# A change to a kernel

A Trainium2 kernel in raw Bass. Each change is traced through the code before it is run; then its result is given, and at the end why.

## The inputs

From the reference program:

~~~python
kernel_name = 'mk_flamingo_gated_d2_seqx_r8_b98d10'
~~~

The reference program's inputs, by name, type and shape:

~~~text
x: float32 [32, 128, 128]
ctx_1024: float32 [32, 128, 128]
g_xattn: float32 [2]
g_ffn: float32 [2]
L0_xattn_Wq: float32 [128, 128]
L0_xattn_bq: float32 [128]
L0_xattn_Wk: float32 [128, 128]
L0_xattn_bk: float32 [128]
L0_xattn_Wv: float32 [128, 128]
L0_xattn_bv: float32 [128]
L0_xattn_Wo: float32 [128, 128]
L0_xattn_bo: float32 [128]
L0_ffn_ln_scale: float32 [128]
L0_ffn_ln_bias: float32 [128]
L0_ffn_attn_w: float32 [128, 128]
L0_ffn_attn_b: float32 [128]
L0_ffn_gate_w: float32 [8, 128]
L0_ffn_w1: float32 [8, 128, 512]
L0_ffn_b1: float32 [8, 512]
L0_ffn_w2: float32 [8, 512, 128]
L0_ffn_b2: float32 [8, 128]
L0_ffn_next_w: float32 [128, 128]
L0_ffn_next_b: float32 [128]
L1_xattn_Wq: float32 [128, 1024]
L1_xattn_Wk: float32 [128, 1024]
L1_xattn_Wv: float32 [128, 1024]
L1_xattn_Wo: float32 [1024, 128]
L1_xattn_bo: float32 [128]
L1_ffn_router_w: float32 [8, 128]
L1_ffn_gate_w: float32 [8, 352, 128]
L1_ffn_up_w: float32 [8, 352, 128]
L1_ffn_down_w: float32 [8, 128, 352]
~~~

## The kernel

This version passes the check below. Parts that the changes do not touch are left out, as marked.

~~~python
from contextlib import ExitStack
import numpy as np
import concourse.bass as bass
from concourse import mybir
ALU = mybir.AluOpType
ACT = mybir.ActivationFunctionType
F32 = mybir.dt.float32
F16 = mybir.dt.float16
BF16 = mybir.dt.bfloat16
I32 = mybir.dt.int32
AX = mybir.AxisListType
P = 128
B = 32
PAIRS = B // 2
# ... lines 15 to 18 left out
E = 8
H0 = 4
# ... lines 21 to 34 left out
def both_products(nc, out, pairs, start=True, stop=True):
    last = None
    for n, (lhsT, rhs) in enumerate(pairs):
        last = nc.tensor.matmul(out, lhsT, rhs, start=start and n == 0, stop=stop and n == len(pairs) - 1,
                                skip_group_check=True)
    return last
class Setup:
    pass
def prepare(nc, ctx, normed, raw, A, k):
    def sb(name, shape, dt=F32):
        return ctx.enter_context(nc.sbuf_tensor(name, shape, dt))
    k.x_sb = sb("x_sb", [P, B + AHEAD, ROW])
    k.ctx_sb = sb("ctx_sb", [P, B + 3, P])
    k.cT = sb("cT", [P, 2, B + 2, P], F16)
    k.cT_hi, k.cT_lo = k.cT[:, 0], k.cT[:, 1]
    k.ident = sb("ident", [P, P])
# ... lines 51 to 53 left out
    k.stack_sel = sb("stack_sel", [P, 4, H, 4, D0], F16)
    k.w0T_hi = sb("w0T_hi", [P, 3, P], F16)
    k.w0T_lo = sb("w0T_lo", [P, 3, P], F16)
# ... lines 57 to 60 left out
    k.attn_wT = sb("attn_wT", [P, P])
    k.next_wT = sb("next_wT", [P, P])
    k.ffn_cols = sb("ffn_cols", [P, 4])
    k.b1 = sb("b1", [P, E, H0])
    k.b2 = sb("b2", [P, E])
    k.w1 = sb("w1", [P, E, H0 * P])
    k.w2 = sb("w2", [P, E, H0, P])
    k.M = sb("M", [P, 2, H, P], F16)
    k.M_hi, k.M_lo = k.M[:, 0], k.M[:, 1]
    k.w_hi = sb("w_hi", [P, SPLIT], F16)
    k.w_lo = sb("w_lo", [P, SPLIT], F16)
# ... lines 72 to 83 left out
    k.ffn0_landed = ctx.enter_context(nc.semaphore("ffn0_landed"))
    k.norms = Norms(nc, normed, k)
    k.pick_strip = k.norms.shared[:, 1, 1].rearrange("p u n -> p (u n)").bitcast(BF16).rearrange("p (j n) -> p j n", j=4)
# ... lines 87 to 89 left out
    k.norms.xn = k.w_raw[:, 0:8 * P].rearrange("p (w s u n) -> p w s u n", w=2, s=2, u=2)
# ... lines 91 to 99 left out
    with ExitStack() as tmp:
        def tb(name, shape, dt=F32):
            return tmp.enter_context(nc.sbuf_tensor(name, shape, dt))
        def sem(name):
            return tmp.enter_context(nc.semaphore(name))
# ... lines 105 to 110 left out
        names = "small_landed g_landed tg_ready zeroed const_ready moved_ready split_hi numbered centred".split()
        small_landed, g_landed, tg_ready, zeroed, const_ready, moved_ready, split_hi, numbered, centred = map(sem, names)
        with nc.Block() as block:
# ... lines 114 to 131 left out
            def _(pool):
                nc.gpsimd.memset(k.ident[:, :], 0.0).then_inc(const_ready, 1)
                nc.gpsimd.iota(numbers[:, :], pattern=[[P, B]], base=0, channel_multiplier=1).then_inc(numbered, 1)
                pool.wait_ge(const_ready, 1)
                nc.gpsimd.affine_select(out=k.ident[:, :], in_=k.ident[:, :], compare_op=ALU.not_equal, fill=1.0,
# ... lines 137 to 159 left out
            def _(pe):
                pe.wait_ge(const_ready, 2)
                pe.wait_ge(small_landed, 16 * 7)
                for n in range(6):
                    nc.tensor.transpose(banks[n][:, 0:P], small[:, n, :], k.ident[:, :]).then_inc(moved_ready, 1)
                pe.wait_ge(centred, 3)
                nc.tensor.transpose(banks[6][:, 0:E], router_c[:, :], k.ident[0:E, 0:E]).then_inc(moved_ready, 1)
            @block.vector
            def _(dve):
# ... lines 169 to 184 left out
                nc.vector.tensor_scalar(router_c[:, :], router[:, :], router_bn[:, 6:7], None, ALU.subtract).then_inc(centred, 1)
# ... lines 186 to 188 left out
                for n in range(3):
                    dve.wait_ge(split_hi, n + 1)
                    nc.vector.tensor_tensor(k.w0T_lo[:, n, :], banks[n][:, 0:P], k.w0T_hi[:, n, :], ALU.subtract).then_inc(split_hi, 1)
# ... lines 192 to 194 left out
                nc.vector.tensor_copy(k.attn_wT[:, :], banks[4][:, 0:P]).then_inc(split_hi, 1)
                nc.vector.tensor_copy(k.next_wT[:, :], banks[5][:, 0:P]).then_inc(split_hi, 1)
# ... lines 197 to 213 left out
def load_weights(nc, sp, A, k):
# ... lines 215 to 221 left out
    for n, name in enumerate(("L0_ffn_ln_scale", "L0_ffn_ln_bias", "L0_ffn_attn_b", "L0_ffn_next_b")):
        sp.dma_start(k.ffn_cols[:, n:n + 1], column(A[name])).then_inc(k.ffn0_landed, 16)
        ffn0 += 16
    sp.dma_start(k.w1[:, :, :], A["L0_ffn_w1"].rearrange("e d h -> d e h")).then_inc(k.ffn0_landed, 16)
    sp.dma_start(k.w2[:, :, :, :].rearrange("p e c n -> p (e c) n"),
                 A["L0_ffn_w2"].rearrange("e (c p) n -> p (e c) n", p=P)).then_inc(k.ffn0_landed, 16)
    with nc.allow_non_contiguous_dma(reason="small bias columns"):
        sp.dma_start(k.b1[:, :, :].rearrange("p e c -> p (e c)"),
                     A["L0_ffn_b1"].rearrange("e (c p) -> p (e c)", p=P)).then_inc(k.ffn0_landed, 16)
        sp.dma_start(k.b2[:, :], A["L0_ffn_b2"].rearrange("e p -> p e")).then_inc(k.ffn0_landed, 16)
# ... lines 232 to 238 left out
def load_rows(nc, sp, k, i, landed, before=None):
# ... lines 240 to 247 left out
class Norms:
    def __init__(self, nc, ctx, k):
        def sb(name, shape):
            return ctx.enter_context(nc.sbuf_tensor("n_" + name, shape, F32))
        def sem(name):
            return ctx.enter_context(nc.semaphore("n_" + name))
# ... lines 254 to 261 left out
        self.primed, self.bn_done, self.stats_ready, self.var_ready, self.rstd_ready, self.ready = map(
            sem, "primed bn_done stats_ready var_ready rstd_ready ready".split())
# ... lines 264 to 269 left out
    def statistics(self, dve, g, w, wait=True):
# ... lines 271 to 281 left out
    def deviations(self, pool, g, w, wait=True):
        pool.wait_ge(self.var_ready, 2 * g + 2)
        if wait:
            pool.wait_ge(self.ready, 4 * (g - 1))
        self.nc.gpsimd.tensor_tensor(self.rstd[:, w, :, :], self.var[:, w, :, :], self.half[:, :, :], ALU.pow).then_inc(self.rstd_ready, 1)
    def normalised(self, dve, g, w):
        dve.wait_ge(self.rstd_ready, g + 1)
        for s in range(2):
            for u in range(2):
                self.nc.vector.tensor_scalar(self.xn[:, w, s, u, :], self.x(2 * g + u), self.stats[:, w, u, 0:1], self.rstd[:, w, s, u:u + 1],
                                             ALU.subtract, ALU.mult).then_inc(self.ready, 1)
def normalise(nc, pool, stats, x_b, out, work, s, count):
    nc.gpsimd.tensor_tensor(work[:, 0:1], stats[:, 1:2], work[:, 3:4], ALU.add).then_inc(s, 1)
    nc.gpsimd.tensor_tensor(out, x_b, stats[:, 0:1].broadcast_to([P, P]), ALU.subtract).then_inc(s, 1)
# ... lines 296 to 299 left out
def first_attention(nc, A, k):
# ... lines 301 to 304 left out
    with ExitStack() as ctx:
        def sb(name, shape, dt=F32):
            return ctx.enter_context(nc.sbuf_tensor("l0_" + name, shape, dt))
        def sem(name):
            return ctx.enter_context(nc.semaphore("l0_" + name))
# ... lines 310 to 314 left out
        xn = k.norms.shared[:, 0]
        bias_row = sb("bias_row", [P, P])
        T_hi = sb("T_hi", [P, P], F16)
        T_lo = sb("T_lo", [P, P], F16)
        qk_hi = sb("qk_hi", [P, 2, 2, P], F16)
        qk_lo = sb("qk_lo", [P, 2, 2, P], F16)
        stack = sb("stack", [P, DEEP, 2, 4, P], F16)
        V = sb("V", [P, 2, H, G])
        neg_max = k.norms.shared[:, 1, 0]
# ... lines 324 to 328 left out
        heads_out, headsT = (k.norms.shared[:, 0, w, 1, :] for w in range(2))
# ... lines 330 to 332 left out
        names = ("primed bn_done stats_ready norm_step xn_ready cT_hi_ready cT_ready bias_added T_moved T_hi_ready T_lo_ready qk_done qk_hi_ready "
                 "qk_lo_ready v_done V_ready q_stacked k_stacked stack_q stack_k scored max_ready maxT_moved maxT_ready shifted "
                 "exp_done pv_done sums_ready sums_moved inv_ready heads_ready heads_moved headsT_ready projected x_done tokens_landed w_hi_ready").split()
        (primed, bn_done, stats_ready, norm_step, xn_ready, cT_hi_ready, cT_ready, bias_added, T_moved, T_hi_ready, T_lo_ready, qk_done, qk_hi_ready,
         qk_lo_ready, v_done, V_ready, q_stacked, k_stacked, stack_q, stack_k, scored, max_ready, maxT_moved, maxT_ready, shifted,
         exp_done, pv_done, sums_ready, sums_moved, inv_ready, heads_ready, heads_moved, headsT_ready, projected, x_done, tokens_landed, w_hi_ready) = map(sem, names)
        def row(t, n):
            return t[:, bass.ds(n, 1), 0:P].rearrange("p a n -> p (a n)")
        def every_step(engine, step):
            for n in range(FIRST, DEEP * LOOP[0]):
                step(n, n, lambda ahead, n=n: 0 <= n + ahead < B)
            with engine.Fori(*LOOP) as i:
# ... lines 345 to 350 left out
        def folded_lo(dve, n):
            dve.wait_ge(k.M_hi_ready, n + 1)
            nc.vector.scalar_tensor_tensor(out=k.M_lo[:, there(n), :], in0=k.fold_bank[n][:, :].rearrange("p (h n) -> p h n", h=4), scalar=k.tg[:, 1:2],
                                           in1=k.M_hi[:, there(n), :], op0=ALU.mult, op1=ALU.subtract).then_inc(k.M_lo_ready, 1)
        k.folded_lo = folded_lo
        with nc.Block() as block:
            @block.sync
            def _(sp):
                for n in range(1, LOADS):
                    load_tokens(sp, A, k, n, tokens_landed)
                k.ffn0_total = load_weights(nc, sp, A, k)
# ... lines 362 to 365 left out
            def _(dve):
# ... lines 367 to 383 left out
                def transposed_lo(n):
                    dve.wait_ge(T_hi_ready, n + 1)
                    nc.vector.tensor_tensor(T_lo[:, :], front_bank[:, 0:P], T_hi[:, :], ALU.subtract).then_inc(T_lo_ready, 1)
                def projected_lo(n, s):
                    dve.wait_ge(qk_hi_ready, 2 * n + 2)
                    for m in range(2):
                        nc.vector.scalar_tensor_tensor(out=qk_lo[:, s % 2, m, :], in0=front_bank[:, (2 + m) * P:(3 + m) * P],
                                                       scalar=k.bias0[:, m:m + 1], in1=qk_hi[:, s % 2, m, :],
                                                       op0=ALU.add, op1=ALU.subtract).then_inc(qk_lo_ready, 1)
# ... lines 393 to 416 left out
                def add_to_x(n):
                    dve.wait_ge(projected, n + 1)
                    dve.wait_ge(bias_added, n + 1)
                    nc.vector.tensor_tensor(row(k.x_sb, n), misc_bank[:, 2 * P:3 * P], row(k.x_sb, n), ALU.add).then_inc(x_done, 1)
                def step(n, s, live):
                    if live(3):
                        transposed_lo(n + 3)
                    if live(-3):
                        add_to_x(n - 3)
# ... lines 426 to 445 left out
                    if isinstance(n, int):
                        if n == 0:
                            k.norms.prime()
                        if n in (B - 4, B - 3):
                            dve.wait_ge(k.norms.primed, 2)
                            k.norms.statistics(dve, n - B + 4, n - B + 4, wait=False)
                        if n in (B - 2, B - 1):
                            k.norms.normalised(dve, n - B + 2, n - B + 2)
                        if n in (B - 1, B):
                            k.norms.statistics(dve, n - B + 3, (n - B + 3) % 2)
# ... lines 456 to 459 left out
            def _(pool):
                pool.wait_ge(primed, 7)
                def step(n, s, live):
# ... lines 463 to 466 left out
                    if s + 5 >= 2:
                        pool.wait_ge(T_moved, b - 1)
# ... lines 469 to 471 left out
                    nc.gpsimd.tensor_tensor(row(k.cT_lo, b), row(k.ctx_sb, b), row(k.cT_hi, b), ALU.subtract).then_inc(cT_ready, 1)
# ... lines 473 to 475 left out
                def split(c):
                    some = bass.ds(c * SPLIT_STEP, SPLIT_STEP)
                    nc.gpsimd.tensor_copy(k.w_hi[:, some], k.w_raw[:, some]).then_inc(w_hi_ready, 1)
                    pool.wait_ge(w_hi_ready, c + 1)
                    nc.gpsimd.tensor_tensor(k.w_lo[:, some], k.w_raw[:, some], k.w_hi[:, some], ALU.subtract)
# ... lines 481 to 483 left out
                with pool.Fori(SPLIT_FROM // DEEP, SPLIT_TO // DEEP) as i:
                    for s in range(DEEP):
                        step(DEEP * i + s, DEEP + s, lambda ahead: True)
                        split(DEEP * i + s - SPLIT_FROM)
                pool.wait_ge(k.norms.primed, 2)
                for g in range(4):
                    k.norms.deviations(pool, g, g % 2, wait=g > 1)
            @block.scalar
            def _(act):
# ... lines 493 to 495 left out
                def transposed_hi(n):
                    act.wait_ge(T_moved, n + 1)
                    nc.scalar.activation(T_hi[:, :], front_bank[:, 0:P], ACT.Copy).then_inc(T_hi_ready, 1)
                def projected_hi(n, s):
                    act.wait_ge(qk_done, n + 1)
                    for m in range(2):
                        nc.scalar.activation(qk_hi[:, s % 2, m, :], front_bank[:, (2 + m) * P:(3 + m) * P], ACT.Identity,
                                             bias=k.bias0[:, m:m + 1]).then_inc(qk_hi_ready, 1)
                def stacked(n, s, m, done, ready):
                    act.wait_ge(done, n + 1)
                    nc.scalar.activation(stack[:, s % DEEP, m].rearrange("p j n -> p (j n)"), stack_bank[:, :], ACT.Copy).then_inc(ready, 1)
# ... lines 507 to 509 left out
                def sums_out(n):
                    act.wait_ge(pv_done, n + 1)
                    nc.scalar.activation(sums[:, :], sum_bank[:, :], ACT.Copy).then_inc(sums_ready, 1)
# ... lines 513 to 530 left out
                for n in range(4):
                    act.wait_ge(k.folded, n // 2 + 1)
                    nc.scalar.activation(k.M_hi[:, there(n), :], k.fold_bank[n][:, :].rearrange("p (h n) -> p h n", h=4), ACT.Identity, scale=k.tg[:, 1:2])\
                        .then_inc(k.M_hi_ready, 1)
            @block.tensor
            def _(pe):
                def transpose(n, s):
                    pe.wait_ge(xn_ready, n + 1)
                    if s >= 1:
                        pe.wait_ge(qk_lo_ready, 2 * n)
                    if s >= 4:
                        pe.wait_ge(V_ready, n - 3)
                    nc.tensor.transpose(front_bank[:, 0:P], xn[:, s % 2, 0, :], k.ident[:, :]).then_inc(T_moved, 1)
                def project(n, beside):
# ... lines 545 to 547 left out
                    for m, (hi, lo) in enumerate(((T_hi[:, :], T_lo[:, :]), (row(k.cT_hi, n), row(k.cT_lo, n)))):
                        last = both_products(nc, front_bank[:, (2 + m) * P:(3 + m) * P],
                                             [(v[:, m, :], t) for v, t in ((k.w0T_hi, hi), (k.w0T_lo, hi), (k.w0T_hi, lo))])
                    last.then_inc(qk_done, 1)
                def project_values(n, s, beside):
# ... lines 553 to 557 left out
                    last = both_products(nc, front_bank[:, P:2 * P], [(row(t, n), v[:, 2, :]) for v, t in
                                                                      ((k.w0T_hi, k.cT_hi), (k.w0T_lo, k.cT_hi), (k.w0T_hi, k.cT_lo))])
                    last.then_inc(v_done, 1)
                def stack_up(n, s, m, done):
# ... lines 562 to 565 left out
                    for j in range(4):
                        sel = [k.stack_sel[:, 2 * m + part, 4 * j:4 * j + 4].rearrange("p h c d -> p (h c d)") for part in range(2)]
                        last = both_products(nc, stack_bank[:, j * P:j * P + P], [(sel[0], qk_hi[:, s % 2, m, :]), (sel[1], qk_lo[:, s % 2, m, :])])
                    last.then_inc(done, 1)
                def score_by_query(n, s, unit):
                    if unit == 0:
                        pe.wait_ge(stack_k, n + 1)
                    if s >= 1 or unit:
                        pe.wait_ge(max_ready, R * n + 2 * unit)
                    for j in range(4):
                        for r in (2 * unit, 2 * unit + 1):
# ... lines 577 to 580 left out
                def transpose_maxima(n, s, beside):
                    if not beside:
                        pe.wait_ge(max_ready, R * n + R)
                    if s >= 3:
                        pe.wait_ge(x_done, n - 2)
                    nc.tensor.transpose(misc_bank[:, 0:P], neg_max[:, s % 2, :], k.ident[:, :]).then_inc(maxT_moved, 1)
                def score_by_key(n, s, unit):
                    if unit == 0:
                        pe.wait_ge(maxT_ready, n + 1)
                    pe.wait_ge(exp_done, R * n + R + 2 * unit)
                    for j in range(4):
                        for r in (2 * unit, 2 * unit + 1):
# ... lines 593 to 595 left out
                    for j in range(4):
                        for r in (2 * unit, 2 * unit + 1):
# ... lines 598 to 610 left out
                def transpose_sums(n):
                    pe.wait_ge(sums_ready, n + 1)
                    for j in range(4):
                        last = nc.tensor.transpose(sum_bank[:, j * P:j * P + P], sums[:, j * P:j * P + P], k.ident[:, :])
                    last.then_inc(sums_moved, 1)
                def transpose_heads(n, s, beside):
                    pe.wait_ge(heads_ready, n + 1)
                    if not beside and s >= 1:
                        pe.wait_ge(x_done, n)
                    nc.tensor.transpose(misc_bank[:, P:2 * P], heads_out[:, :], k.ident[:, :]).then_inc(heads_moved, 1)
                def project_heads(n):
                    pe.wait_ge(headsT_ready, n + 1)
                    nc.tensor.matmul(misc_bank[:, 2 * P:3 * P], headsT[:, :], k.wo0[:, :], start=True, stop=True).then_inc(projected, 1)
                def fold(u):
                    for t in range(4):
                        for half in range(2):
                            some = slice(HD1 * half, HD1 * half + HD1)
                            last = nc.tensor.matmul(k.fold_bank[2 * u + half][:, t * P:t * P + P], k.wvT[some, 4 * u + t, :], k.wo1[some, 4 * u + t, :],
                                                    start=True, stop=True, tile_position=(HD1 * half, 0))
                    last.then_inc(k.folded, 1)
                def step(n, s, live):
                    if live(1):
                        score_by_query(n + 1, s + 1, 0)
                    if live(-1):
                        score_by_key(n - 1, s - 1, 1)
                    if live(0):
                        transpose_maxima(n, s, live(1))
                    if live(-2):
                        transpose_sums(n - 2)
                    if isinstance(n, int) and n == B:
                        pe.wait_ge(k.late_landed, 16 * 2)
                        fold(0)
                    if isinstance(n, int) and n == B + 1:
                        fold(1)
                    if live(0):
                        project_values(n, s, live(3))
                    if live(2):
                        stack_up(n + 2, s + 2, 0, q_stacked)
                    if live(3):
                        project(n + 3, live(0))
                    if live(1):
                        score_by_query(n + 1, s + 1, 1)
                    if live(0):
                        score_by_key(n, s, 0)
                    if live(2):
                        stack_up(n + 2, s + 2, 1, k_stacked)
                    if live(-2):
                        transpose_heads(n - 2, s - 2, live(0))
                    if live(-1):
                        weigh(n - 1, s - 1, live(0))
                    if live(4):
                        transpose(n + 4, s + 4)
                    if live(-2):
                        project_heads(n - 2)
                for n in range(WARM_UP):
                    nc.tensor.matmul(sum_bank[:, :], k.pick_half[:, 0, :], k.pick_half[:, 0:4, :].rearrange("p h n -> p (h n)"),
                                     start=True, stop=True)
                every_step(pe, step)
def first_ffn(nc, A, k, norms):
    with ExitStack() as ctx:
        def sb(name, shape, dt=F32):
            return ctx.enter_context(nc.sbuf_tensor("f0_" + name, shape, dt))
        def sem(name):
            return ctx.enter_context(nc.semaphore("f0_" + name))
# ... lines 675 to 688 stand in the diff
            def _(sp):
                for c, (c0, rows) in enumerate(CHUNKS):
                    sp.dma_start(k.downT[0:rows, c, :, :].rearrange("p e n -> p (e n)"), A["L1_ffn_down_w"][c0:c0 + rows, :]).then_inc(k.down_landed, 16)
# ... lines 692 to 698 stand in the diff
                    nc.vector.tensor_copy(znT[:, w, 0, :], t_bank[:, 0:2 * P]).then_inc(T_ready, 1)
                    nc.vector.tensor_scalar(znT[:, w, 1, :], t_bank[:, 2 * P:4 * P], k.ffn_cols[:, 0:1], k.ffn_cols[:, 1:2],
                                            ALU.mult, ALU.add).then_inc(T_ready, 1)
# ... lines 702 to 707 stand in the diff
                    dve.wait_ge(back_done, g + 1)
                    for u in range(2):
                        nc.vector.scalar_tensor_tensor(out=norms.x(2 * g + u), in0=attn_bank[:, (2 + u) * P:(3 + u) * P], scalar=k.tg[:, 2:3],
                                                       in1=norms.x(2 * g + u), op0=ALU.mult, op1=ALU.add).then_inc(x_done, 1)
                k.folded_lo(dve, 2)
                transposed(0, 0)
                k.folded_lo(dve, 3)
# ... lines 715 to 733 stand in the diff
                nc.scalar.activation(unit[:, 1:2], unit[:, 0:1], ACT.Gelu)
                act.wait_ge(k.ffn0_landed, k.ffn0_total)
                def hidden(g, e):
                    for c in range(H0):
# ... lines 738 to 752 stand in the diff
                def transpose(g, w):
                    pe.wait_ge(norms.ready, 4 * g + 4)
                    for s in range(2):
# ... lines 756 to 791 stand in the diff
        def sb(name, shape, dt=F32):
            return ctx.enter_context(nc.sbuf_tensor("l1_" + name, shape, dt))
        def sem(name):
            return ctx.enter_context(nc.semaphore("l1_" + name))
        carrier = sb("carrier", [P, 3])
        taker = sb("taker", [P, 8])
        bn = sb("bn", [P, 2, 6])
        stats = sb("stats", [P, 2, 2])
        work = sb("work", [P, 2, 4])
        xn = sb("xn", [P, 2, P])
        bias_row = sb("bias_row", [P, P])
        T_hi = sb("T_hi", [P, P], F16)
        T_lo = sb("T_lo", [P, P], F16)
        qk_hi = sb("qk_hi", [P, 2, 2, H // 2, P], F16)
        qk_lo = sb("qk_lo", [P, 2, 2, H // 2, P], F16)
        qk = k.w1[:, 0:4, :].rearrange("p (u m) n -> p u m n", u=2)
        Z = sb("Z", [P, 2, H, P + 1])
        neg_max = sb("neg_max", [P, P])
        neg_maxT = sb("neg_maxT", [P, P], BF16)
        probs = sb("probs", [P, H, P])
        inv = sb("inv", [P, H])
        acc = sb("acc", [P, 2, ROW])
        rows = sb("rows", [P, 2, ROW])
        rowsT = sb("rowsT", [P, 2, P])
        logits = sb("logits", [P, 2, E])
        best = sb("best", [P, 2])
        equal = sb("equal", [P, 2, E])
        less8 = sb("less8", [P, E])
        first = sb("first", [P, 2])
        onehot = sb("onehot", [P, 2, E], BF16)
        before = sb("before", [P, P], BF16)
        ones = sb("ones", [P, P], BF16)
        ranks = sb("ranks", [P, 3, E])
        place = sb("place", [P, 2, E])
        slot = sb("slot", [P, 2])
        slot_i = sb("slot_i", [P, 2], mybir.dt.uint32)
        region = sb("region", [P, E])
        ends = sb("ends", [P, E])
        tiles_i = sb("tiles_i", [1, E], I32)
        tiles = sb("tiles", [1, E])
        upto = sb("upto", [1, 2, 4 + E])
        skip = sb("skip", [1, E])
        tile_no_i = sb("tile_no_i", [1, LISTED, E], I32)
        tile_no = sb("tile_no", [1, LISTED, E])
        passed = sb("passed", [1, LISTED, E])
        skipped = sb("skipped", [1, LISTED, E])
        owner = sb("owner", [1, LISTED])
        offset = sb("offset", [1, LISTED])
        digit = sb("digit", [1, TILES_STEP])
        digits = sb("digits", [1, LISTED // TILES_STEP, TILES_STEP])
        code = sb("code", [1, LISTED // TILES_STEP])
        tz_bank, qk_bank = (ctx.enter_context(nc.psum_tensor(f"l1_{name}", [P, 512], F32)) for name in ("tz", "qk_bank"))
        a_bank, b_bank, pv_bank = (
            [ctx.enter_context(nc.psum_tensor(f"l1_{name}{n}", [P, 512], F32)) for n in range(2)]
            for name in ("a", "b", "pv"))
        names = ("primed bn_done stats_ready norm_step xn_ready bias_added T_moved T_hi_ready T_lo_ready qk_done qk_ready qk_hi_ready qk_lo_ready "
                 "z_done Z_ready scored max_ready maxT_moved maxT_ready shifted exp_done pv_done inv_ready "
                 "summed x_done consts ones_ready rowsT_moved rowsT_ready routed chosen chose ranked placing slots_ready scattered "
                 "tiling ends_ready").split()
        (primed, bn_done, stats_ready, norm_step, xn_ready, bias_added, T_moved, T_hi_ready, T_lo_ready, qk_done, qk_ready, qk_hi_ready, qk_lo_ready,
         z_done, Z_ready, scored, max_ready, maxT_moved, maxT_ready, shifted, exp_done, pv_done, inv_ready,
         summed, x_done, consts, ones_ready, rowsT_moved, rowsT_ready, routed, chosen, chose, ranked, placing, slots_ready, scattered,
# ... lines 854 to 858 left out
        with nc.Block() as block:
# ... lines 860 to 867 left out
            def _(dve):
# ... lines 869 to 884 left out
                nc.vector.memset(acc[:, :, :], 0.0).then_inc(x_done, 2)
                def transposed_lo(n):
                    dve.wait_ge(T_hi_ready, n + 1)
                    nc.vector.tensor_tensor(T_lo[:, :], tz_bank[:, 0:P], T_hi[:, :], ALU.subtract).then_inc(T_lo_ready, 1)
# ... lines 889 to 897 left out
                def sums(n, w, m):
# ... lines 899 to 904 left out
                    for h, total in enumerate((row(k.x_sb, n), acc[:, w, 0:P])):
                        j = 2 * m + h
                        if m == 0 and h == 1:
                            dve.wait_ge(x_done, n + 1)
# ... lines 909 to 962 left out
                dve.wait_ge(x_done, 2)
# ... lines 964 to 1023 left out
                with dve.Fori(1, PAIRS) as i:
# ... lines 1025 to 1029 left out
                j = PAIRS - 1
# ... lines 1031 to 1045 left out
                dve.wait_ge(placing, 5 * PAIRS)
                then(nc.vector.scalar_tensor_tensor(out=tiles_i[:, :], in0=ends[0:1, :], scalar=float(P - 1), in1=region[0:1, :],
                                                    op0=ALU.add, op1=ALU.subtract))
# ... lines 1049 to 1073 left out
            def _(pool):
# ... lines 1075 to 1081 left out
                def bias(n, column):
# ... lines 1083 to 1089 left out
                def rows_out(n, u, j=None):
# ... lines 1091 to 1093 left out
                    nc.gpsimd.tensor_tensor(rows[:, u, :].rearrange("p (a n) -> p a n", a=1), k.x_sb[:, bass.ds(n, 1), :],
                                            acc[:, u, :].rearrange("p (a n) -> p a n", a=1), ALU.add).then_inc(x_done, 1)
                def rests(n, w):
                    for u in range(2):
                        for m in range(2):
                            pool.wait_ge(qk_hi_ready, 4 * n + 2 * u + m + 1)
                            nc.gpsimd.tensor_tensor(qk_lo[:, w, m, Q * u:Q * u + Q].rearrange("p t n -> p (t n)"), qk[:, u, m, :],
                                                    qk_hi[:, w, m, Q * u:Q * u + Q].rearrange("p t n -> p (t n)"), ALU.subtract).then_inc(qk_lo_ready, 1)
                def pair(i, j=None):
                    for u in range(2):
                        n = 2 * i + u
                        pool.wait_ge(T_moved, n + 1)
                        normal(n + 2, u)
                        bias(n + 2, 4 + u)
# ... lines 1108 to 1121 left out
                for u in range(2):
                    bias(u, 4 + u)
# ... lines 1124 to 1126 left out
                with pool.Fori(1, PAIRS) as i:
                    pair(i, i - 1)
                scatter(PAIRS - 1)
                pool.wait_ge(scattered, 16 * B)
            @block.scalar
            def _(act):
                act.wait_ge(primed, 6)
                nc.scalar.activation(carrier[:, 2:3], carrier[:, 0:1], ACT.Exp).then_inc(exp_done, 4)
                def transposed_hi(n):
                    act.wait_ge(T_moved, n + 1)
                    nc.scalar.activation(T_hi[:, :], tz_bank[:, 0:P], ACT.Copy).then_inc(T_hi_ready, 1)
                def projected(n, m, u):
                    act.wait_ge(qk_done, 4 * n + 2 * u + m + 1)
                    act.wait_ge(qk_lo_ready, 4 * n + 2 * u + m + 1)
                    nc.scalar.activation(qk[:, u, m, :], qk_bank[:, :], ACT.Copy).then_inc(qk_ready, 1)
                def projected_hi(n, w, m, u):
                    act.wait_ge(qk_ready, 4 * n + 2 * u + m + 1)
                    nc.scalar.activation(qk_hi[:, w, m, Q * u:Q * u + Q].rearrange("p t n -> p (t n)"), qk[:, u, m, :], ACT.Copy)\
# ... lines 1145 to 1150 left out
                def z_out(n, w, q):
                    act.wait_ge(z_done, Q * n + q + 1)
                    nc.scalar.activation(Z[:, w, Q * q:Q * q + Q, 0:P], tz_bank[:, :].rearrange("p (h n) -> p h n", h=Q), ACT.Copy)\
# ... lines 1154 to 1163 left out
                with act.Fori(0, PAIRS) as i:
# ... lines 1165 to 1189 left out
            def _(pe):
                pe.wait_ge(primed, 6)
                def transpose(n, w, wait=True):
                    pe.wait_ge(xn_ready, n + 1)
                    if wait:
                        pe.wait_ge(Z_ready, Q * n - Q + 2)
                    nc.tensor.transpose(tz_bank[:, 0:P], xn[:, w, :], k.ident[:, :]).then_inc(T_moved, 1)
                def project(n, m, u, wait=True):
# ... lines 1198 to 1201 left out
                    hi, lo = ((row(k.cT_hi, n), row(k.cT_lo, n)) if m else (T_hi[:, :], T_lo[:, :]))
                    for t in range(Q):
                        w_hi, w_lo = (v[:, m, Q * u + t, :] for v in (k.wqk_hi, k.wqk_lo))
                        last = both_products(nc, qk_bank[:, t * P:t * P + P], [(w_hi, hi), (w_lo, hi), (w_hi, lo)])
                    last.then_inc(qk_done, 1)
                def project_context(n, w, q):
# ... lines 1208 to 1211 left out
                    last = both_products(nc, tz_bank[:, :],
# ... lines 1213 to 1227 left out
                def transpose_maxima(n):
                    pe.wait_ge(max_ready, 4 * n + 4)
                    nc.tensor.transpose(a_bank[0][:, 0:P], neg_max[:, :], k.ident[:, :]).then_inc(maxT_moved, 1)
# ... lines 1231 to 1245 left out
                def route_transpose(j, v):
                    pe.wait_ge(x_done, 2 * j + v + 3)
                    nc.tensor.transpose(pv_bank[1 - v][:, SIDE:SIDE + P], rows[:, v, 0:P], k.ident[:, :]).then_inc(rowsT_moved, 1)
# ... lines 1249 to 1253 left out
                def route_ranks(j):
                    pe.wait_ge(chose, 2 * j + 2)
                    for v, parts in enumerate(([(before, 0)], [(before, 1), (ones, 0)], [(ones, 0), (ones, 1)])):
                        last = both_products(nc, pv_bank[1][:, SIDE + v * E:SIDE + v * E + E], [(t[:, :], onehot[:, u, :]) for t, u in parts])
# ... lines 1258 to 1274 left out
                for u in range(2):
                    for m in range(2):
# ... lines 1277 to 1281 left out
                        last = both_products(nc, tz_bank[:, :],
# ... lines 1283 to 1319 left out
                with pe.Fori(1, PAIRS) as i:
# ... lines 1321 to 1326 left out
                pe.wait_ge(x_done, B + 2)
                for v in range(2):
                    route_transpose(PAIRS - 1, v)
                keep_awake(nc, k, b_bank[0], 2)
                route_logits(PAIRS - 1)
                keep_awake(nc, k, b_bank[0], 5)
                route_ranks(PAIRS - 1)
                keep_awake(nc, k, b_bank[0], 4)
                pe.wait_ge(slots_ready, PAIRS)
# ... lines 1336 to 1339 left out
def second_ffn(nc, k, out):
# ... lines 1341 to 1344 left out
    with ExitStack() as ctx:
        def sb(name, shape, dt=F32):
            return ctx.enter_context(nc.sbuf_tensor("f1_" + name, shape, dt))
        def sem(name):
            return ctx.enter_context(nc.semaphore("f1_" + name))
# ... lines 1350 to 1360 left out
        T_hi = sb("T_hi", [P, 2, U * P], F16)
        T_lo = sb("T_lo", [P, 2, U * P], F16)
        silu = sb("silu", [P, 2, I1])
        hid = sb("hid", [P, 2, I1])
        hidT = sb("hidT", [P, 2, WIDE])
        result = sb("result", [P, 2, U, P])
# ... lines 1367 to 1371 left out
        names = ("primed zeroed taker_ready bn_done stats_ready var_ready rstd_done rstd_ready hn_ready T_moved T_hi_ready T_lo_ready gate_done up_done "
                 "silu_ready hid_ready hidT_moved hidT_ready down_done token_ready result_ready stored_even stored_odd").split()
        (primed, zeroed, taker_ready, bn_done, stats_ready, var_ready, rstd_done, rstd_ready, hn_ready, T_moved, T_hi_ready, T_lo_ready, gate_done, up_done,
         silu_ready, hid_ready, hidT_moved, hidT_ready, down_done, token_ready, result_ready, stored_even, stored_odd) = map(sem, names)
# ... lines 1376 to 1380 left out
        def every_step(engine, step):
            for i in range(3):
                step(i, i // 2, i % 2, lambda ahead, i=i: 0 <= i + ahead < STEPS)
            with engine.Fori(1, LOOP) as m:
# ... lines 1385 to 1388 left out
        with nc.Block() as block:
            @block.sync
            def _(sp):
                load_rows(nc, sp, k, 2, k.rows_landed[0])
                load_rows(nc, sp, k, 3, k.rows_landed[1])
                with sp.Fori(2, STEPS // 2) as m:
# ... lines 1395 to 1398 left out
            def _(dve):
# ... lines 1400 to 1429 left out
                def transposed_lo(i, p):
                    dve.wait_ge(T_hi_ready, U * i + U)
                    nc.vector.tensor_tensor(T_lo[:, p, :], t_bank[:, 0:U * P], T_hi[:, p, :], ALU.subtract).then_inc(T_lo_ready, U)
                def first_lo(v):
                    dve.wait_ge(T_hi_ready, v + 1)
                    nc.vector.tensor_tensor(T_lo[:, 0, tile(v)], first_bank[v][:, 0:P], T_hi[:, 0, tile(v)], ALU.subtract).then_inc(T_lo_ready, 1)
                def hidden(i, v, w):
                    dve.wait_ge(up_done, U * i + v + 1)
                    dve.wait_ge(silu_ready, U * i + v + 1)
                    nc.vector.tensor_tensor(hid[:, w, :], up_bank[w][:, 0:I1], silu[:, w, :], ALU.mult).then_inc(hid_ready, 1)
                def results(i, v, half_i, p):
# ... lines 1441 to 1445 left out
                    nc.vector.scalar_tensor_tensor(out=result[:, p, v, :], in0=out_bank[:, 0:P], scalar=k.tg[:, 3:4],
                                                   in1=row(U * i + v), op0=ALU.mult, op1=ALU.add).then_inc(result_ready, 1)
                def step(i, half_i, p, live):
                    begins = isinstance(i, int) and i == 0
                    for v in range(U):
                        if live(0):
                            hidden(i, v, (p + v) % 2)
# ... lines 1453 to 1475 left out
            def _(pool):
# ... lines 1477 to 1491 left out
                def scatter(i, p):
# ... lines 1493 to 1496 left out
                    for v in range(U):
                        nc.gpsimd.indirect_dma_start(out, bass.IndirectOffsetOnAxis(token[:, p, v:v + 1], 0), result[:, p, v, :], None,
# ... lines 1499 to 1511 left out
            def _(act):
                act.wait_ge(primed, 2)
                nc.scalar.activation(carrier[:, 2:3], carrier[:, 0:1], ACT.Silu)
                def normalised(i, v, p):
                    act.wait_ge(rstd_ready, U * i + v + 1)
                    nc.scalar.activation(hn[:, v, :], row(U * i + v), ACT.Identity, bias=shift[:, p, v:v + 1],
                                         scale=rstd[:, p, v:v + 1]).then_inc(hn_ready, 1)
                def transposed_hi(i, p):
                    act.wait_ge(T_moved, U * i + U)
                    nc.scalar.activation(T_hi[:, p, :], t_bank[:, 0:U * P], ACT.Copy).then_inc(T_hi_ready, U)
                def first_hi(v):
                    act.wait_ge(T_moved, v + 1)
                    nc.scalar.activation(T_hi[:, 0, tile(v)], first_bank[v][:, 0:P], ACT.Copy).then_inc(T_hi_ready, 1)
# ... lines 1525 to 1527 left out
                def hidden_transposed(n, w):
                    act.wait_ge(hidT_moved, n + 1)
                    nc.scalar.activation(hidT[:, w, :], hT_bank[w][:, 0:WIDE], ACT.Copy).then_inc(hidT_ready, 1)
# ... lines 1531 to 1552 left out
            def _(pe):
# ... lines 1554 to 1557 left out
                def transpose(i):
                    pe.wait_ge(hn_ready, U * i + U)
                    for v in range(U):
                        last = nc.tensor.transpose(t_bank[:, v * P:v * P + P], hn[:, v, :], k.ident[:, :])
                    last.then_inc(T_moved, U)
                def first_transpose(v):
                    pe.wait_ge(hn_ready, v + 1)
                    nc.tensor.transpose(first_bank[v][:, 0:P], hn[:, v, :], k.ident[:, :]).then_inc(T_moved, 1)
                def first_products(i, v, p, e, need):
# ... lines 1567 to 1570 left out
                    for hi, lo, bank, done in ((k.gate_hi, k.gate_lo, gate_bank, gate_done), (k.up_hi, k.up_lo, up_bank, up_done)):
                        weights = [t[:, bass.ds(e, 1), :].rearrange("p a n -> p (a n)") for t in (hi, lo)]
                        both_products(nc, bank[w][:, 0:I1], [(T[0], weights[0]), (T[0], weights[1]), (T[1], weights[0])]).then_inc(done, 1)
                def transpose_hidden(n, w):
                    pe.wait_ge(hid_ready, n + 1)
                    for c, (c0, height) in enumerate(CHUNKS):
                        last = nc.tensor.transpose(hT_bank[w][0:height, c * P:c * P + P], hid[:, w, c0:c0 + height], k.ident[:, :])
# ... lines 1578 to 1613 left out
def build(nc, A, out):
    with ExitStack() as ctx:
        k = Setup()
        with ExitStack() as normed:
            with ExitStack() as raw, ExitStack() as banks:
# ... lines 1619 to 1621 left out
                first_ffn(nc, A, k, k.norms)
# ... lines 1623 to 1647 left out
~~~

## The check

Each version is built for the chip and then run in the instruction-level simulator with its race detector on. The run must end, and the outputs must be finite and agree with the reference within bounds. A version can fail by a data race, a semaphore race, a deadlock, NaN or inf, wrong values, a read of memory that it has not written, or a refusal by the build. The simulator fills memory that was never written with NaN and refuses most reads of bytes that still belong to an earlier tile.

## Change 1, to the kernel above

~~~diff
--- before.py
+++ after.py
@@ -675,14 +675,18 @@
         unit = sb("unit", [P, 3])
         znT = sb("znT", [P, 2, 2, 2 * P])
         xaT = sb("xaT", [P, 2 * P])
+        xa_hi = sb("xa_hi", [P, 2 * P], F16)
+        xa_lo = sb("xa_lo", [P, 2 * P], F16)
+        w1_hi = sb("w1_hi", [P, 2, H0 * P], F16)
+        w1_lo = sb("w1_lo", [P, 2, H0 * P], F16)
         hid = sb("hid", [P, H0, 2 * P])
         eoT = sb("eoT", [P, 2 * P])
         outT = sb("outT", [P, 2 * P])
         t_bank, attn_bank, eo_bank, next_bank = (ctx.enter_context(nc.psum_tensor(f"f0_bank{n}", [P, 512], F32)) for n in range(4))
         hid_bank = k.fold_bank
-        names = ("primed T_moved T_ready attn_done xa_ready "
+        names = ("primed T_moved T_ready attn_done xa_ready xa_hi_ready xa_lo_ready w1_hi_ready w1_lo_ready "
                  "hid_done hid_ready eo_done eo_ready next_done outT_ready back_done x_done").split()
-        (primed, T_moved, T_ready, attn_done, xa_ready,
+        (primed, T_moved, T_ready, attn_done, xa_ready, xa_hi_ready, xa_lo_ready, w1_hi_ready, w1_lo_ready,
          hid_done, hid_ready, eo_done, eo_ready, next_done, outT_ready, back_done, x_done) = map(sem, names)
         with nc.Block() as block:
             @block.sync
@@ -692,7 +696,6 @@
             @block.vector
             def _(dve):
                 nc.vector.memset(unit[:, 0:1], 0.0).then_inc(primed, 1)
-                nc.vector.memset(unit[:, 2:3], 0.0).then_inc(x_done, 2)
                 dve.wait_ge(k.ffn0_landed, k.ffn0_total)
                 def transposed(g, w):
                     dve.wait_ge(T_moved, g + 1)
@@ -702,6 +705,8 @@
                 def attended(g, w):
                     dve.wait_ge(T_ready, 2 * g + 1)
                     dve.wait_ge(attn_done, g + 1)
+                    if g:
+                        dve.wait_ge(xa_lo_ready, g)
                     nc.vector.scalar_tensor_tensor(out=xaT[:, :], in0=attn_bank[:, 0:2 * P], scalar=k.ffn_cols[:, 2:3],
                                                    in1=znT[:, w, 0, :], op0=ALU.add, op1=ALU.add).then_inc(xa_ready, 1)
                 def add_to_x(g):
@@ -715,19 +720,43 @@
                 attended(0, 0)
                 transposed(1, 1)
                 norms.normalised(dve, 2, 0)
-                with dve.Fori(0, 2) as m:
-                    for e in range(E):
-                        g, w = m * E + e, 1 - e % 2
+                for g in range(PAIRS):
+                    w = 1 - g % 2
+                    if g + 1 < PAIRS:
                         attended(g + 1, w)
+                    if g + 2 < PAIRS:
                         transposed(g + 2, 1 - w)
+                    if g + 3 < PAIRS:
                         norms.normalised(dve, g + 3, w)
+                    if g:
+                        add_to_x(g - 1)
+                    if g + 4 < PAIRS:
                         norms.statistics(dve, g + 4, 1 - w)
-                        add_to_x(g)
+                add_to_x(PAIRS - 1)
             @block.gpsimd
             def _(pool):
-                with pool.Fori(0, 2) as m:
-                    for e in range(E):
-                        norms.deviations(pool, m * E + e + 4, e % 2)
+                pool.wait_ge(k.ffn0_landed, k.ffn0_total)
+                def split(g):
+                    if g >= 2:
+                        pool.wait_ge(hid_done, H0 * (g - 1))
+                    nc.gpsimd.tensor_copy(w1_hi[:, g % 2, :], k.w1[:, g % E, :]).then_inc(w1_hi_ready, 1)
+                    pool.wait_ge(w1_hi_ready, g + 1)
+                    nc.gpsimd.tensor_tensor(w1_lo[:, g % 2, :], k.w1[:, g % E, :], w1_hi[:, g % 2, :], ALU.subtract).then_inc(w1_lo_ready, 1)
+                def attended_lo(g):
+                    pool.wait_ge(xa_hi_ready, g + 1)
+                    if g:
+                        pool.wait_ge(hid_done, H0 * g)
+                    nc.gpsimd.tensor_tensor(xa_lo[:, :], xaT[:, :], xa_hi[:, :], ALU.subtract).then_inc(xa_lo_ready, 1)
+                split(0)
+                attended_lo(0)
+                split(1)
+                for g in range(PAIRS):
+                    if g and g + 3 < PAIRS:
+                        norms.deviations(pool, g + 3, 1 - g % 2)
+                    if g + 1 < PAIRS:
+                        attended_lo(g + 1)
+                    if g + 2 < PAIRS:
+                        split(g + 2)
             @block.scalar
             def _(act):
                 act.wait_ge(primed, 1)
@@ -738,15 +767,28 @@
                         act.wait_ge(hid_done, H0 * g + c + 1)
                         nc.scalar.activation(hid[:, c, :], hid_bank[c][:, 0:2 * P], ACT.Gelu, bias=k.b1[:, e, c:c + 1])\
                             .then_inc(hid_ready, 1)
+                def attended_hi(g):
+                    act.wait_ge(xa_ready, g + 1)
+                    if g:
+                        act.wait_ge(hid_done, H0 * g)
+                    nc.scalar.activation(xa_hi[:, :], xaT[:, :], ACT.Copy).then_inc(xa_hi_ready, 1)
+                def result(g):
+                    act.wait_ge(next_done, g + 1)
+                    if g:
+                        act.wait_ge(back_done, g)
+                    nc.scalar.activation(outT[:, :], next_bank[:, 0:2 * P], ACT.Gelu, bias=k.ffn_cols[:, 3:4]).then_inc(outT_ready, 1)
+                attended_hi(0)
                 hidden(0, 0)
-                with act.Fori(0, 2) as m:
-                    for e in range(E):
-                        g = m * E + e
-                        act.wait_ge(eo_done, g + 1)
-                        nc.scalar.activation(eoT[:, :], eo_bank[:, 0:2 * P], ACT.Identity, bias=k.b2[:, e:e + 1]).then_inc(eo_ready, 1)
-                        act.wait_ge(next_done, g + 1)
-                        nc.scalar.activation(outT[:, :], next_bank[:, 0:2 * P], ACT.Gelu, bias=k.ffn_cols[:, 3:4]).then_inc(outT_ready, 1)
-                        hidden(g + 1, (e + 1) % E)
+                for g in range(PAIRS):
+                    if g:
+                        result(g - 1)
+                    if g + 1 < PAIRS:
+                        attended_hi(g + 1)
+                    act.wait_ge(eo_done, g + 1)
+                    nc.scalar.activation(eoT[:, :], eo_bank[:, 0:2 * P], ACT.Identity, bias=k.b2[:, g % E:g % E + 1]).then_inc(eo_ready, 1)
+                    if g + 1 < PAIRS:
+                        hidden(g + 1, (g + 1) % E)
+                result(PAIRS - 1)
             @block.tensor
             def _(pe):
                 pe.wait_ge(k.ffn0_landed, k.ffn0_total)
@@ -756,36 +798,46 @@
                         for u in range(2):
                             last = nc.tensor.transpose(t_bank[:, (2 * s + u) * P:(2 * s + u + 1) * P], norms.xn[:, w, s, u, :], k.ident[:, :])
                     last.then_inc(T_moved, 1)
-                def attend(g, w, back=True):
+                def attend(g, w):
                     pe.wait_ge(T_ready, 2 * g + 2)
-                    if back:
+                    if g > 2:
+                        pe.wait_ge(x_done, 2 * (g - 2))
+                    nc.tensor.matmul(attn_bank[:, 0:2 * P], k.attn_wT[:, :], znT[:, w, 1, :], start=True, stop=True).then_inc(attn_done, 1)
+                def first_product(g):
+                    pe.wait_ge(w1_lo_ready, g + 1)
+                    pe.wait_ge(xa_lo_ready, g + 1)
+                    for c in range(H0):
+                        hi, lo = (t[:, g % 2, c * P:c * P + P] for t in (w1_hi, w1_lo))
+                        both_products(nc, hid_bank[c][:, 0:2 * P], [(hi, xa_hi[:, :]), (lo, xa_hi[:, :]), (hi, xa_lo[:, :])]).then_inc(hid_done, 1)
+                def back(g):
+                    pe.wait_ge(outT_ready, g + 1)
+                    pe.wait_ge(xa_ready, min(g + 3, PAIRS))
+                    if g:
                         pe.wait_ge(x_done, 2 * g)
-                    nc.tensor.matmul(attn_bank[:, 0:2 * P], k.attn_wT[:, :], znT[:, w, 1, :], start=True, stop=True).then_inc(attn_done, 1)
-                def first_product(g, e):
-                    pe.wait_ge(xa_ready, g + 1)
+                    for u in range(2):
+                        last = nc.tensor.transpose(attn_bank[:, (2 + u) * P:(3 + u) * P], outT[:, u * P:u * P + P], k.ident[:, :])
+                    last.then_inc(back_done, 1)
+                transpose(0, 0)
+                attend(0, 0)
+                transpose(1, 1)
+                first_product(0)
+                for g in range(PAIRS):
+                    e = g % E
+                    if g + 1 < PAIRS:
+                        attend(g + 1, 1 - g % 2)
+                    if g + 2 < PAIRS:
+                        transpose(g + 2, g % 2)
                     for c in range(H0):
-                        nc.tensor.matmul(hid_bank[c][:, 0:2 * P], k.w1[:, e, c * P:c * P + P], xaT[:, :],
-                                         start=True, stop=True).then_inc(hid_done, 1)
-                transpose(0, 0)
-                attend(0, 0, back=False)
-                transpose(1, 1)
-                first_product(0, 0)
-                with pe.Fori(0, 2) as m:
-                    for e in range(E):
-                        g = m * E + e
-                        for c in range(H0):
-                            pe.wait_ge(hid_ready, H0 * g + c + 1)
-                            last = nc.tensor.matmul(eo_bank[:, 0:2 * P], k.w2[:, e, c, :], hid[:, c, :], start=c == 0, stop=c == H0 - 1)
-                        last.then_inc(eo_done, 1)
-                        attend(g + 1, 1 - e % 2)
-                        transpose(g + 2, e % 2)
-                        pe.wait_ge(eo_ready, g + 1)
-                        nc.tensor.matmul(next_bank[:, 0:2 * P], k.next_wT[:, :], eoT[:, :], start=True, stop=True).then_inc(next_done, 1)
-                        first_product(g + 1, (e + 1) % E)
-                        pe.wait_ge(outT_ready, g + 1)
-                        for u in range(2):
-                            last = nc.tensor.transpose(attn_bank[:, (2 + u) * P:(3 + u) * P], outT[:, u * P:u * P + P], k.ident[:, :])
-                        last.then_inc(back_done, 1)
+                        pe.wait_ge(hid_ready, H0 * g + c + 1)
+                        last = nc.tensor.matmul(eo_bank[:, 0:2 * P], k.w2[:, e, c, :], hid[:, c, :], start=c == 0, stop=c == H0 - 1)
+                    last.then_inc(eo_done, 1)
+                    if g:
+                        back(g - 1)
+                    if g + 1 < PAIRS:
+                        first_product(g + 1)
+                    pe.wait_ge(eo_ready, g + 1)
+                    nc.tensor.matmul(next_bank[:, 0:2 * P], k.next_wT[:, :], eoT[:, :], start=True, stop=True).then_inc(next_done, 1)
+                back(PAIRS - 1)
 def second_attention(nc, k):
     Q = 4
     with ExitStack() as ctx:
~~~

### Trace

1. Hunks in order.
- Buffers: adds `xa_hi`, `xa_lo` [P,256] F16, `w1_hi`, `w1_lo` [P,2,512] F16, and four semaphores.
- DVE: drops the `x_done` preload of 2; `attended` gains a wait on `xa_lo_ready`; the loop is unrolled over g = 0..15, with `add_to_x(g - 1)` and guards.
- Pool: `split`, `attended_lo` and guarded `deviations`.
- ACT: `attended_hi`, `result` moved one trip later.
- PE: `attend` waits on `x_done`; `first_product` in three F16 products; `back` moved one trip later.

2. Space. The growth is 512+512+2048+2048 = 5120 bytes per partition. The total cannot be formed, because many allocations are left out. `second_attention` allocates much more (Z alone 2*16*129*4 = 16512 bytes if H = 16), against about 21 KiB in this phase: znT 4096, xaT 1024, hid 4096, eoT and outT 2048, plus 5120 = 16396 with `unit`. `k.w_raw` is live for `norms.xn`, so part of the space picture is unseen. Semaphores grow by four; the phase then has 17 against about 39 in the second attention.

3. Operand legality. `both_products(nc, hid_bank[c][:, 0:2 * P], [(hi, xa_hi), (lo, xa_hi), (hi, xa_lo)])` has F16 on both sides, [128,128] stationary and 256 moving, F32 in PSUM. Pool reads only SBUF: `k.w1[:, g % E, :]`, `w1_hi`, `xaT`, `xa_hi`. F32 minus F16 into F16 is the form of the kernel's own `cT_lo`, and the engine computes in fp32. All shapes match: 512 and 256 columns. `k.ffn0_landed` covers w1 and w2, and Pool waits the total. ACT reads `xaT` after `xa_ready`.

4. Counts at DVE. Before the loop come `attended(0,0)`, `transposed(1,1)`, `normalised(2,0)`; in trip g come attended(g+1), transposed(g+2), normalised(g+3), add_to_x(g-1), statistics(g+4). `xa_ready` reaches 16, one per `attended`. `x_done` gives 2 per `add_to_x`: after add_to_x(g) it is 2g+2. PE `attend(g)` for g > 2 waits 2(g-2), i.e. add_to_x(g-3) done. `back(g)` waits 2g, so add_to_x(g-1) done. At g = 15, that is 30.

5. Deadlock walk, start. PE: transpose(0), attend(0), transpose(1), first_product(0). DVE transposed(0), attended(0) -> xa_ready 1. ACT attended_hi(0) -> 1. Pool split(0), attended_lo(0) (wait xa_hi_ready 1), split(1) with no `hid_done` wait. first_product(0) runs, `hid_done` 4. ACT hidden(0) -> `hid_ready` 4. DVE transposed(1) needs transpose(1), which PE issues before first_product(0).

6. Trip 0. PE attend(1): waits T_ready 4, which is met. transpose(2) needs `ready` 12, from normalised(2), which needs `rstd_ready` 3; the earlier phase's Pool did deviations for g 0..3, giving 4. DVE attended(1): attn_done 2, xa_lo_ready 1, fine. DVE transposed(2) needs transpose(2): fine. normalised(3) needs `rstd_ready` 4: met. statistics(4). PE eo(0) needs `hid_ready` 4. ACT attended_hi(1): xa_ready 2, hid_done 4: fine. Pool attended_lo(1): xa_hi_ready 2, hid_done 4. Then ACT eoT after eo_done 1. PE first_product(1) needs w1_lo_ready 2 and xa_lo_ready 2. Then PE waits `eo_ready` 1 and does next(0). ACT hidden(1) follows.

7. Trip 1. PE attend(2): T_ready 6, which needs transposed(2). transpose(3): ready 16. eo(1) waits hid_ready 8. back(0): outT_ready 1 from ACT result(0) at trip 1, next_done 1: fine. back(0) waits xa_ready 3, from attended(2), whose attn_done 3 comes from attend(2) earlier in this trip, and xa_lo_ready 2 from Pool attended_lo(2-1), done. DVE trip 1: attended(2), transposed(3), normalised(4) waits `rstd_ready` 5 <- Pool trip 1 `deviations(4)`, which waits `var_ready` 10 and `ready` 4*3 = 12. statistics(4) was issued at DVE trip 0, so var_ready 10 is met; ready 16 was reached at normalised(3). Then DVE add_to_x(0) needs back_done 1.
Pool reaches deviations(4) after attended_lo(1) and split(2). split(2) waits hid_done 4*(2-1) = 4: met by first_product(0).

8. Middle trip g = 5. Pool: deviations(8) waits var_ready 18 (statistics(8) at DVE trip 4) and ready 28 (normalised(6) at trip 3); then attended_lo(6) waits xa_hi_ready 6+1 = 7 and hid_done 24 (first_product(5), PE trip 4); then split(7) waits hid_done 24. ACT: result(4), attended_hi(6) waits xa_ready 7 <- DVE attended(6) waits attn_done 7 and xa_lo_ready 6 <- Pool attended_lo(5) at its trip 4. PE: attend(6) waits T_ready 14 (transposed(6), DVE trip 4) and x_done 8 (add_to_x(3), DVE trip 4); transpose(7) waits ready 32 (normalised(7), DVE trip 4); eo(5); back(4) waits xa_ready 7 and x_done 8; first_product(6). DVE trip 4's add_to_x(3) needs back_done 4, from back(3) in PE trip 4. No edge points forward.

9. Is deviations(g+3) missing any g? g runs 1..12, giving 4..15. Pool count `rstd_ready` reaches 16. w = 1 - g%2: g = 1 gives 0 for 4, g = 2 gives 1 for 5; the parity matches. statistics(g+4, 1 - w) has 1 - w = g%2, right. Statistics run 4..15, at g 0..11. normalised(g+3, w), w = 1 - g%2, g up to 12. Good.

10. Slots of `norms`. normalised(g+3) overwrites `xn` slot (g+3)%2, read by transpose(g+1). DVE ran transposed(g+2) just before, which waited `T_moved` g+3, so that PE read is complete. Statistics(g+4) overwrites `stats`/`var` of the same parity as g+2, whose normalised finished on the same engine before; its own waits are left out. In the passing order normalised preceded statistics(g+4) with one `add_to_x` after; now the `add_to_x` lies between. Could omitted statistics waits use something that vanished? Only `x_done` is altered, and `statistics` belongs to `Norms`, which has no such semaphore. Does statistics(g+4) read x rows that add_to_x changes? Rows 2(g+4).. against 2(g-1)..: disjoint.

11. `znT` slots. transposed(g+2, 1-w) writes slot g%2, read by PE attend(g) and by attended(g) on DVE. DVE attended(g+1) waited attn_done g+2, so attend(g) is complete. attended(g)'s DVE read of `znT[:, w, 0]`: it is an earlier instruction of the same queue; a write after read in program order, with attended(g+1) between. xa_lo_ready g+1 waited in attended(g+1) implies attended(g) complete, through xa_hi_ready. Closed.

12. `t_bank`. transpose(g+2) overwrites it while DVE transposed(g+1) reads. PE attend(g+1) waited T_ready 2(g+1)+2 just before: closed. The prologue transpose(1) follows attend(0), which waits T_ready 2.

13. `xaT`, single. attended(g+1) overwrites after xa_lo_ready g+1, i.e. attended_lo(g) finished; ACT attended_hi(g) completed since Pool waited xa_hi_ready g+1. `xa_hi`: attended_hi(g+1) waits hid_done 4(g+1), i.e. first_product(g) complete; but Pool attended_lo(g) also reads `xa_hi`: first_product(g) waited xa_lo_ready g+1, closed. `xa_lo` rewrite waits hid_done 4g for g: closed.

14. `w1_hi`/`w1_lo`. split(g) waits hid_done 4(g-1), that is first_product(g-2) complete. The `w1_hi` copy against Pool's own read of it in split(g-2): that read's completion is w1_lo_ready g-1, which first_product(g-2) awaited. The read of `w1_hi` in the subtraction waits w1_hi_ready g+1. first_product(g) awaits w1_lo_ready g+1, so both are complete.

15. hid banks. first_product(g+1) overwrites hid_bank[c], read by hidden(g). PE eo(g) waited hid_ready 4g+4 in the same trip: closed. For g = 0 the banks are `k.fold_bank`; banks 2 and 3 are read by `folded_lo(dve, 2)` and `(dve, 3)`. folded_lo(3) comes after transposed(0) and before attended(0), so xa_ready 1 follows both on DVE. The old first_product waited xa_ready directly. Now it waits xa_lo_ready 1 <- xa_hi_ready 1 <- xa_ready 1. Does xa_ready 1 imply folded_lo(3) complete? DVE is strict FIFO, and attended(0) is later on it, the ordering the old code also relied on. ACT's M_hi reads are in the previous block.

16. `hid` SBUF. hidden(g+1) writes after ACT's eo_done g+1 wait: PE reads of hid(g) complete. eo_bank: eo(g+1) writes after PE waited eo_ready g+1 before next(g). `eoT`: the write at trip g needs next(g-1) complete: result(g-1) waited next_done g first. next_bank: next(g) overwrites what result(g-1) reads; PE back(g-1) waited outT_ready g just before: closed.

17. `outT`: result(g) waits back_done g, i.e. back(g-1): complete, so the write is ordered. ACT trip g: result(g-1) waits back_done g-1, from PE trip g-1. At the end result(15) waits next_done 16 and back_done 15, from back(14) in PE trip 15.

18. `attn_bank` is one bank shared by attend (cols 0:256) and back (cols 256:512), read by DVE attended and add_to_x. A PE write with a DVE read in flight is a conflict.
- attend(g+1) at PE trip g: the DVE reads in flight could be attended(g) or add_to_x(g-2). attended(g): PE first_product(g) waited xa_lo_ready g+1, after xa_ready g+1: done. add_to_x(g-2): back(g-2) was issued in trip g-1; attend(g+1) waits x_done 2(g-1), met only when add_to_x(g-2) finished. The guard `g > 2` on attend's argument: attend(3), trip 2, waits x_done 2, add_to_x(0). attend(2), trip 1: no back issued yet, so no wait needed.
- back(g-1) in trip g: attended reads in flight: attended(g+1), awaited by xa_ready min(g+2,16). add_to_x(g-2): awaited by x_done 2(g-1). Closed; back(15) waits xa_ready 16 and x_done 30.

19. `has_written` bits in that bank: attend is one start=True matmul, and back's are transposes; nothing accumulates. eo_bank accumulates over c with no other matmul into that bank between. hid_bank[c] groups of three are consecutive, one bank each.

20. Can the new attend wait deadlock? PE trip g attend(g+1) needs add_to_x(g-2), DVE trip g-1, after attended(g), transposed(g+1), normalised(g+2), whose PE sources attend(g), transpose(g+1) lie in trip g-1. normalised(g+2) needs Pool deviations(g+2) in Pool trip g-1, after attended_lo(g-1) and split(g) of trip g-2; split(g) waits hid_done 4(g-1), first_product(g-2), PE trip g-3. Fine. Pool deviations(g+2) also waits var_ready from DVE trip g-2, fine.

21. Last trips. g = 14: attend(15), no transpose(16); back(13) waits xa_ready 16 <- attended(15), DVE trip 14. Trip 15: back(14) waits xa_ready min(17,16) = 16, x_done 28 <- add_to_x(13) in DVE trip 14. ACT trip 15: result(14), eo(15), then result(15). PE back(15) needs add_to_x(14), DVE trip 15, before the final add_to_x(15). Pool split(15) at g = 13, attended_lo(15) at g = 14. All terminate.

22. Dropped waits and tail. The look-ahead stages of the old loop overran by some trips, and the removal trims their reads of spare rows. `x_done` increments now come only from add_to_x; each later wait counts an exact prefix. `unit[:, 2:3]` is simply unused. ACT's second dummy GELU still reads `unit[:, 0:1]`. `k.w1` is read by Pool until split(15), and is reused as `qk` only in a later block.

23. Precision and semaphores. Three F16 products leave error near 2^-21 relative; weights small in F16 lose some low bits by subnormals, still far finer than a single F16. Instruction growth from unrolling 16 trips is only fetch traffic. Routing later depends on x, so an expert choice could flip only on near ties.

24. Weighing. No fault was found. The riskiest access is `back(g-1)` and `attend(g+1)` in `attn_bank` beside DVE reads, closed by `pe.wait_ge(xa_ready, min(g + 3, PAIRS))` and both `x_done` waits. What remains is unseen: SBUF room for 5 KiB and tolerance. The forecast is a pass.

Verdict before the run: it passes the check (chance of passing: 82 in 100).

### Result

The version passed the check. It also gave the right result on a Trainium2 chip.

## Why change 1 passed

A near version failed with a data race:

~~~text
PsumBankConflict: PSUM bank conflict (core 0): PE WRITE(f0_bank1) and the earlier DVE READ(f0_bank1) both use PSUM bank 5, partitions 0-31, and nothing orders them: the earlier instruction is DVE instruction #803 and engine PE is only synchronized with DVE instructions through #801.
[cut]
~~~

From that version to this one:

~~~diff
--- before.py
+++ after.py
@@ -813,4 +813,6 @@
                     pe.wait_ge(outT_ready, g + 1)
                     pe.wait_ge(xa_ready, min(g + 3, PAIRS))
+                    if g:
+                        pe.wait_ge(x_done, 2 * g)
                     for u in range(2):
                         last = nc.tensor.transpose(attn_bank[:, (2 + u) * P:(3 + u) * P], outT[:, u * P:u * P + P], k.ident[:, :])
~~~

`attn_bank` is one PSUM bank: `attend` and `back` write it from PE, while `attended` and `add_to_x` read it on DVE. The Trainium skill calls two engines in one bank and quadrant at once a collision, whatever the columns.

The easiest place to break is `back(g)` against `add_to_x(g - 1)`. Through g = 13, `pe.wait_ge(xa_ready, min(g + 3, PAIRS))` waits for attended(g+2). DVE issues that one trip after add_to_x(g-1), so the older reads are covered by DVE's FIFO. At g = 14 the count is capped at 16, which is attended(15). In DVE trip 14, transposed, normalised and statistics are all guarded off, and add_to_x(13) comes after attended(15). The cap therefore says nothing about add_to_x(13) for back(14), or about add_to_x(14) for back(15). Only `pe.wait_ge(x_done, 2 * g)`, with values 28 and 30, orders them. attend(15) waits only for 26.

The near version lacks just that wait. Its message names a PE write and DVE read #803 in `f0_bank1`, with PE synchronized only through #801. This fits attended(15) at #801 and a read of add_to_x(13) at #803; the trip is likely, since the message prints none. The rule comes from the message and the skill; the cap comes from the code.

The trace in hindsight. The forecast was right. Step 18 decided it, closing `back` with both `xa_ready` and `x_done`; step 21 gave the values that matter, 16 and 28 for back(14). Neither said that `x_done` is indispensable only for the last two calls, where `min` caps the other wait.

False words:
- Step 2, "about 21 KiB in this phase": its own list sums to 16396 bytes including the 12 of `unit`, about 16 KiB.
- Step 22, "second dummy GELU": the code prints one such activation into `unit`.

The run settles the open doubts on SBUF room and on tolerance for these inputs. The waits inside `statistics`, in step 10, rested on left-out lines. The separate chip result was also right.

To carry over. When an unrolled software pipeline caps a wait with `min(g + 3, PAIRS)`, check the last trips separately: a count that covered an earlier-issued PSUM read by queue order may stop covering it, and the writer must then be ordered after that read in another way, here by `pe.wait_ge(x_done, 2 * g)`.
